# Per-head refill sequence on the sync queue: V loads, projection-part layout and the next Wk/Wq weight fetch

A Trainium2 kernel in raw Bass, reviewed for correctness before it was run.

## The reference

~~~python
import numpy as np
import jax
import jax.numpy as jnp
def _softmax(x, axis=-1):
    return jax.nn.softmax(x, axis=axis)
def _gelu(x):
    return jax.nn.gelu(x, approximate=True)
def _silu(x):
    return jax.nn.silu(x)
def _sigmoid(x):
    return jax.nn.sigmoid(x)
def _layernorm(x, axis=-1, eps=1e-05):
    m = jnp.mean(x, axis=axis, keepdims=True)
    v = jnp.var(x, axis=axis, keepdims=True)
    return (x - m) / jnp.sqrt(v + eps)
def _scatter_add(tgt, idx, src, axis=0):
    return tgt.at[idx].add(src)
def _segment_sum(src, seg, n):
    return jax.ops.segment_sum(src, seg, n)
kernel_name = 'mk_prb_d1_jaxref_r8_79e585'
def setup_inputs(seed: int=0):
    np.random.seed(seed)
    _w = jnp.asarray
    def _L0_attn_setup():
        import jax, jax.numpy as jnp
        import numpy as np
        B, S, E, H, D = (1, 256, 128, 16, 64)
        LAM_INIT = 0.8
        LN_EPS = 1e-05
        key = jax.random.key(seed)
        ks = jax.random.split(key, 6)
        w = 0.02
        return {'X': jax.random.normal(ks[0], (B, S, E), dtype=jnp.float32), 'Wq': jax.random.normal(ks[1], (H, E, 2 * D), dtype=jnp.float32) * w, 'bq': jnp.zeros((H, 2 * D), dtype=jnp.float32), 'Wk': jax.random.normal(ks[2], (H, E, 2 * D), dtype=jnp.float32) * w, 'bk': jnp.zeros((H, 2 * D), dtype=jnp.float32), 'Wv': jax.random.normal(ks[3], (H, E, D), dtype=jnp.float32) * w, 'bv': jnp.zeros((H, D), dtype=jnp.float32), 'Wo': jax.random.normal(ks[4], (H * D, E), dtype=jnp.float32) * w, 'bo': jnp.zeros((E,), dtype=jnp.float32), 'gamma': jnp.ones((E,), dtype=jnp.float32), 'beta': jnp.zeros((E,), dtype=jnp.float32), 'lam': jnp.float32(0.5)}
    _L0_attn_in = _L0_attn_setup()
    def _L0_ffn_setup():
        import jax, jax.numpy as jnp
        import numpy as np
        from jax import lax
        B, N, D, H, E, K = (16, 128, 128, 512, 8, 2)
        key = jax.random.key(seed)
        ks = jax.random.split(key, 12)
        s = 0.02
        return {'x': jax.random.normal(ks[0], (B, N, D), jnp.float32), 'alpha': jnp.asarray(0.9, jnp.float32), 'w_gate': jax.random.normal(ks[1], (D, E), jnp.float32) * s, 'b_gate': jnp.zeros((E,), jnp.float32), 'W1m': jax.random.normal(ks[2], (D, H), jnp.float32) * s, 'b1m': jnp.zeros((H,), jnp.float32), 'W2m': jax.random.normal(ks[3], (H, D), jnp.float32) * s, 'b2m': jnp.zeros((D,), jnp.float32), 'W1e': jax.random.normal(ks[4], (E, D, H), jnp.float32) * s, 'b1e': jnp.zeros((E, H), jnp.float32), 'W2e': jax.random.normal(ks[5], (E, H, D), jnp.float32) * s, 'b2e': jnp.zeros((E, D), jnp.float32)}
    _L0_ffn_in = _L0_ffn_setup()
    _d = {'L0_attn_X': _L0_attn_in['X'], 'L0_attn_Wq': _L0_attn_in['Wq'], 'L0_attn_bq': _L0_attn_in['bq'], 'L0_attn_Wk': _L0_attn_in['Wk'], 'L0_attn_bk': _L0_attn_in['bk'], 'L0_attn_Wv': _L0_attn_in['Wv'], 'L0_attn_bv': _L0_attn_in['bv'], 'L0_attn_Wo': _L0_attn_in['Wo'], 'L0_attn_bo': _L0_attn_in['bo'], 'L0_attn_gamma': _L0_attn_in['gamma'], 'L0_attn_beta': _L0_attn_in['beta'], 'L0_attn_lam': _L0_attn_in['lam'], 'L0_ffn_alpha': _L0_ffn_in['alpha'], 'L0_ffn_w_gate': _L0_ffn_in['w_gate'], 'L0_ffn_b_gate': _L0_ffn_in['b_gate'], 'L0_ffn_W1m': _L0_ffn_in['W1m'], 'L0_ffn_b1m': _L0_ffn_in['b1m'], 'L0_ffn_W2m': _L0_ffn_in['W2m'], 'L0_ffn_b2m': _L0_ffn_in['b2m'], 'L0_ffn_W1e': _L0_ffn_in['W1e'], 'L0_ffn_b1e': _L0_ffn_in['b1e'], 'L0_ffn_W2e': _L0_ffn_in['W2e'], 'L0_ffn_b2e': _L0_ffn_in['b2e']}
    _x0 = _d['L0_attn_X']
    _d['L0_attn_X'] = jax.random.normal(jax.random.fold_in(jax.random.key(seed), 1), (2, 1024, 128), dtype=_x0.dtype)
    del _x0
    return _d
def reference(L0_attn_X, L0_attn_Wq, L0_attn_bq, L0_attn_Wk, L0_attn_bk, L0_attn_Wv, L0_attn_bv, L0_attn_Wo, L0_attn_bo, L0_attn_gamma, L0_attn_beta, L0_attn_lam, L0_ffn_alpha, L0_ffn_w_gate, L0_ffn_b_gate, L0_ffn_W1m, L0_ffn_b1m, L0_ffn_W2m, L0_ffn_b2m, L0_ffn_W1e, L0_ffn_b1e, L0_ffn_W2e, L0_ffn_b2e):
    def _L0_attn_ref(X, Wq, bq, Wk, bk, Wv, bv, Wo, bo, gamma, beta, lam):
        import jax, jax.numpy as jnp
        import numpy as np
        B, S, E, H, D = (1, 256, 128, 16, 64)
        LAM_INIT = 0.8
        LN_EPS = 1e-05
        Q = jnp.einsum('bse,hec->bhsc', X, Wq) + bq[None, :, None, :]
        K = jnp.einsum('bse,hec->bhsc', X, Wk) + bk[None, :, None, :]
        V = jnp.einsum('bse,hed->bhsd', X, Wv) + bv[None, :, None, :]
        d = Wv.shape[-1]
        Q1, Q2 = (Q[..., :d], Q[..., d:])
        K1, K2 = (K[..., :d], K[..., d:])
        s = 1.0 / jnp.sqrt(jnp.float32(d))
        A1 = jnp.einsum('bhqd,bhkd->bhqk', Q1, K1) * s
        A2 = jnp.einsum('bhqd,bhkd->bhqk', Q2, K2) * s
        P = jax.nn.softmax(A1, axis=-1) - lam * jax.nn.softmax(A2, axis=-1)
        O = jnp.einsum('bhqk,bhkd->bhqd', P, V)
        Ocat = jnp.transpose(O, (0, 2, 1, 3)).reshape(O.shape[0], O.shape[2], -1)
        Y = Ocat @ Wo + bo
        mu = jnp.mean(Y, axis=-1, keepdims=True)
        var = jnp.var(Y, axis=-1, keepdims=True)
        Yn = (Y - mu) * jax.lax.rsqrt(var + LN_EPS) * gamma + beta
        return Yn * (1.0 - LAM_INIT)
    def _L0_ffn_ref(x, alpha, w_gate, b_gate, W1m, b1m, W2m, b2m, W1e, b1e, W2e, b2e):
        import jax, jax.numpy as jnp
        import numpy as np
        from jax import lax
        B, N, D, H, E, K = (16, 128, 128, 512, 8, 2)
        main = jax.nn.gelu(x @ W1m + b1m) @ W2m + b2m
        logits = jnp.mean(x, axis=1) @ w_gate + b_gate
        probs = jax.nn.softmax(logits, axis=-1)
        top_vals, top_idx = lax.top_k(probs, K)
        gate_w = top_vals / jnp.sum(top_vals, axis=-1, keepdims=True)
        W1g = W1e[top_idx]
        b1g = b1e[top_idx]
        W2g = W2e[top_idx]
        b2g = b2e[top_idx]
        h = jax.nn.gelu(jnp.einsum('bnd,bkdh->bknh', x, W1g) + b1g[:, :, None, :])
        eo = jnp.einsum('bknh,bkhd->bknd', h, W2g) + b2g[:, :, None, :]
        expert_out = jnp.einsum('bk,bknd->bnd', gate_w, eo)
        a = jnp.clip(alpha, 0.1, 1.0)
        return a * main + (1.0 - a) * expert_out
    x = L0_attn_X
    xn = _layernorm(x, axis=-1)
    x = x + _L0_attn_ref(xn, L0_attn_Wq, L0_attn_bq, L0_attn_Wk, L0_attn_bk, L0_attn_Wv, L0_attn_bv, L0_attn_Wo, L0_attn_bo, L0_attn_gamma, L0_attn_beta, L0_attn_lam) + _L0_ffn_ref(xn, L0_ffn_alpha, L0_ffn_w_gate, L0_ffn_b_gate, L0_ffn_W1m, L0_ffn_b1m, L0_ffn_W2m, L0_ffn_b2m, L0_ffn_W1e, L0_ffn_b1e, L0_ffn_W2e, L0_ffn_b2e)
    return x
_drawn_inputs = setup_inputs
def setup_inputs(seed=0):
    import zlib
    import numpy as np
    out = dict(_drawn_inputs(seed))
    spreads = {'L0_attn_bq': (0.0, 0.8),
     'L0_attn_bk': (0.0, 2.0),
     'L0_attn_bv': (0.0, 0.74),
     'L0_attn_bo': (0.0, 0.282),
     'L0_attn_gamma': (1.0, 0.2),
     'L0_attn_beta': (0.0, 0.471),
     'L0_ffn_b_gate': (0.0, 0.763),
     'L0_ffn_b1m': (0.0, 0.404),
     'L0_ffn_b2m': (0.0, 0.1),
     'L0_ffn_b1e': (0.0, 0.8),
     'L0_ffn_b2e': (0.0, 0.8)}
    factors = {'L0_attn_Wq': 8.0,
     'L0_attn_Wk': 8.0,
     'L0_attn_Wv': 8.0,
     'L0_ffn_w_gate': 8.0,
     'L0_ffn_W1e': 8.0,
     'L0_ffn_W2e': 8.0}
    for name, (base, spread) in spreads.items():
        noise = np.random.default_rng([zlib.crc32(name.encode()), seed]).standard_normal(out[name].shape)
        drawn = base * np.exp(spread * noise) if base else spread * noise
        out[name] = jnp.asarray(drawn.astype(out[name].dtype))
    for name, factor in factors.items():
        out[name] = (out[name] * factor).astype(out[name].dtype)
    return out
~~~

## The kernel before

This version passed the check below.

Parts that the change does not touch are left out, as marked.

~~~python
from contextlib import ExitStack
import concourse.bass as bass
from concourse import mybir
F32 = mybir.dt.float32
F32R = mybir.dt.float32r
U32 = mybir.dt.uint32
ALU = mybir.AluOpType
ACT = mybir.ActivationFunctionType
AX = mybir.AxisListType
P = 128
B, S, E = 2, 1024, 128
H, D = 16, 64
TOK = B * S
NT = TOK // P
TB = S // P
IT = B * H
STEPS = IT * TB
QB = 4
KC = S // P
HID, NEXP, TOPK = 512, 8, 2
HC = HID // P
SETS = 1 + B * TOPK
LAG = 3
BANK = 512
UNITS = B * (1 + TOPK) * HC
SET_STEPS = 4 + 2 * SETS + 4 * B
OUT_LAG = 3
GELU_LAG = 2
Z_BUFS = 4
SQRT_AT = 10
BODY = 2 * TB
PROJ_AT = (1, 3)
SPLIT_W_AT = 5
PART_DMAS = 12
LN_EPS = 1e-5
OUT_SCALE = 0.2
QK_SCALE = 0.125
GELU_A, GELU_C = 0.044715, 0.7978845608028654
def build(nc, X, Wq, bq, Wk, bk, Wv, bv, Wo, bo, gamma, beta, lam,
          alpha, w_gate, b_gate, W1m, b1m, W2m, b2m, W1e, b1e, W2e, b2e, out):
    v_scratch = nc.dram_tensor("v_scratch", (NT, P, H * D), F32, kind="Internal").ap()
    gate_scratch = nc.dram_tensor("gate_scratch", (1, B * TOPK), F32, kind="Internal").ap()
    with ExitStack() as ctx:
        def sb(name, cols, dt=F32):
            return ctx.enter_context(nc.sbuf_tensor(name, [P, cols], dt))
        def sem(name):
            return ctx.enter_context(nc.semaphore(name))
        x_all = sb("x_all", NT * E)
        x3 = x_all[:, :].rearrange("p (t e) -> p t e", e=E)
        xT_hi = sb("xT_hi", TOK, F32R)
        xT_lo = sb("xT_lo", TOK, F32R)
        y_acc = sb("y_acc", NT * E)
        y3 = y_acc[:, :].rearrange("p (t e) -> p t e", e=E)
        wo_dup = sb("wo_dup", H * E)
        wo3 = wo_dup[:, :].rearrange("p (h e) -> p h e", e=E)
        work = sb("work", 8192)
        pt = sb("pt", 8192)
        q_st = sb("q_st", 2 * 2 * S, F32R)
        k_hi = sb("k_hi", 2 * 2 * S, F32R)
        k_lo = sb("k_lo", 2 * 2 * S, F32R)
        v_h = sb("v_h", 2 * KC * D)
        p_mix = sb("p_mix", 4 * S)
        o_t = sb("o_t", 2 * BANK)
        ident = sb("ident", P)
        w1_raw = sb("w1_raw", SETS * HID)
        w2 = sb("w2", SETS * HC * E)
        wqk_raw = sb("wqk_raw", 2 * P)
        wqk_hi = sb("wqk_hi", 2 * P, F32R)
        wqk_lo = sb("wqk_lo", 2 * P, F32R)
        qk_bias = sb("qk_bias", 4 * H)
        bk_in, bq_in = qk_bias[:, 0:H], qk_bias[:, H:2 * H]
        bias_of = qk_bias[:, 2 * H:4 * H]
        b1_col = sb("b1_col", SETS * HC)
        b2_bc = sb("b2_bc", SETS * E)
        gb_bc = sb("gb_bc", 3 * E)
        small = sb("small", 512)
        top_idx = sb("top_idx", 8, U32)
        sum_x, mean_x, var_x = (small[:, i * NT:(i + 1) * NT] for i in range(3))
        std_x, rstd_x, tmp_x = (small[:, i * NT:(i + 1) * NT] for i in range(3, 6))
        rowsum = small[:, 96:100]
        mean_tok = small[:, 100:102]
        lam_neg = small[:, 102:103]
        a_mix = small[:, 103:104]
        a_rest = small[:, 104:105]
        coef = small[:, 105:105 + SETS]
        coef_half = small[:, 110:110 + SETS]
        gates = small[:, 116:120]
        logit, prob = small[0:B, 120:128], small[0:B, 128:136]
        lg_max, lg_sum = small[0:B, 136:137], small[0:B, 137:138]
        top8 = small[0:B, 138:146]
        gate_w = small[0:B, 146:148]
        bg_bc = small[0:B, 148:156]
        neg_max = small[:, 160:164]
        l_sum = small[:, 164:172]
        l1_neg = small[:, 172:174]
        l_inv = small[:, 176:176 + 32]
        wg = small[:, 208:216]
        lam_in = small[:, 216:217]
        al_in = small[:, 217:218]
        bias_now = [small[:, 238 + 2 * i:240 + 2 * i] for i in range(2)]
        zero, eighth = small[:, 242:243], small[:, 243:244]
        part_hi, part_lo = ([work[:, (i + j) * S:(i + j + 1) * S] for i in (0, 2)] for j in range(2))
        e2_buf = work[:, 4 * S:8 * S]
        pt4 = pt[:, :].rearrange("p (n c q) -> p n c q", n=2, c=KC)
        qs4 = q_st[:, :].rearrange("p (n s t) -> p n s t", n=2, s=2)
        kh4 = k_hi[:, :].rearrange("p (n s t) -> p n s t", n=2, s=2)
        kl4 = k_lo[:, :].rearrange("p (n s t) -> p n s t", n=2, s=2)
        vh4 = v_h[:, :].rearrange("p (n c d) -> p n c d", n=2, c=KC)
        bv_bc = o_t[:, :]
        wv_raw = w1_raw[:, 0:H * D]
        wv_hi, wv_lo = k_hi[:, 2 * S:2 * S + H * D], k_lo[:, 2 * S:2 * S + H * D]
        v_st = pt[:, :].rearrange("p (t n) -> p t n", t=TB)
        w1_hi, w1_lo = ([t[:, i * HID:(i + 1) * HID] for i in range(SETS - 1)] for t in (q_st, k_hi))
        w1_hi.append(k_lo[:, 0:HID])
        w1_lo.append(k_lo[:, HID:2 * HID])
        hidden = [pt[:, i * S:(i + 1) * S] for i in range(4)]
        z_buf = [work[:, i * S:(i + 1) * S] for i in range(Z_BUFS)]
        t_buf = [work[:, (4 + i) * S:(5 + i) * S] for i in range(Z_BUFS)]
        y_sq = pt[:, 4 * S:6 * S].rearrange("p (t e) -> p t e", e=E)
        w1r3 = w1_raw[:, :].rearrange("p (s n) -> p s n", s=SETS)
        w24 = w2[:, :].rearrange("p (s c e) -> p s c e", s=SETS, c=HC)
        ps = ctx.enter_context(nc.psum_tensor("ps", [P, 8 * BANK], F32))
        slot = [ps[:, i * S:(i + 1) * S] for i in range(3)]
        pt_ps = ps[:, 6 * BANK:7 * BANK]
        o_ps = ps[:, 7 * BANK:8 * BANK]
        x_loaded = [sem(f"x_loaded{b}") for b in range(B)]
        small_loaded, bias_loaded = sem("small_loaded"), sem("bias_loaded")
        wv_loaded, wo_loaded, experts_loaded = sem("wv_loaded"), sem("wo_loaded"), sem("experts_loaded")
        id_ready, ln_step, sqrt_done = sem("id_ready"), sem("ln_step"), sem("sqrt_done")
        xn_ready, xt_ps, xt_hi, xt_lo = sem("xn_ready"), sem("xt_ps"), sem("xt_hi"), sem("xt_lo")
        wv_split, v_mm, v_evac = sem("wv_split"), sem("v_mm"), sem("v_evac")
        v_stored = [sem(f"v_stored{i}") for i in range(TB)]
        route, route_mm, route_act = sem("route"), sem("route_mm"), sem("route_act")
        gates_out, gates_in, set_step = sem("gates_out"), sem("gates_in"), sem("set_step")
        bias_table, bias_ready = sem("bias_table"), sem("bias_ready")
        w_loaded, w_split, proj_mm = sem("w_loaded"), sem("w_split"), sem("proj_mm")
        hi_done, lo_done, parts_loaded = sem("hi_done"), sem("lo_done"), sem("parts_loaded")
        v_loaded = [sem(f"v_loaded{i}") for i in range(2)]
        s_ready, max_done, exp_done = sem("s_ready"), sem("max_done"), sem("exp_done")
        recip_done = sem("recip_done")
        scaled, mix_done = sem("scaled"), sem("mix_done")
        pt_ready, pt_evac = sem("pt_ready"), sem("pt_evac")
        pv_done, o_evac, y_mm, y_evac = sem("pv_done"), sem("o_evac"), sem("y_mm"), sem("y_evac")
        w1_split, h_mm, z_done = sem("w1_split"), sem("h_mm"), sem("z_done")
        cubic, arg_done = sem("cubic"), sem("arg_done")
        tanh_done, h_done, out_mm, f_out = sem("tanh_done"), sem("h_done"), sem("out_mm"), sem("f_out")
        y_started, lny, lny_sqrt = sem("y_started"), sem("lny"), sem("lny_sqrt")
        stored = sem("stored")
        def after(eng, s, count):
            if not isinstance(count, int) or count > 0:
                eng.wait_ge(s, count)
        def now(g, k, lag=0):
            return not isinstance(g, int) or 0 <= g * BODY + k - lag < STEPS
        def attention(eng, step, lag, beside=None):
            for k in range(BODY):
                step(0, k)
            with eng.Fori(1, STEPS // BODY - 1) as g:
                for k in range(BODY):
                    step(g, k)
            for k in range(BODY):
                step(STEPS // BODY - 1, k)
            for k in range(lag):
                step(STEPS // BODY, k)
                if beside:
                    beside(k)
        TILES = []
        for k in range(BODY):
            TILES += [(k, 0), (k, 1)] + [(k, "proj")] * (k % TB in PROJ_AT)
        SLOT = {tile: n % 3 for n, tile in enumerate(TILES)}
        assert len(TILES) % 3 == 0
        def slot_free(g, tile):
            n = TILES.index(tile) - 3
            g, (k, what) = (g, TILES[n]) if n >= 0 else (g - 1, TILES[n])
            if isinstance(g, int) and (g < 0 or (what == "proj" and not now(g, k, -TB))):
                return None
            if what == "proj":
                return lo_done, 2 * (2 * g + k // TB) + 3 + PROJ_AT.index(k % TB)
            return exp_done, 2 * (g * BODY + k) + what + 1
        block = ctx.enter_context(nc.Block())
        @block.sync
        def _(sp):
            xv = X.rearrange("b (t p) e -> p (b t) e", p=P)
            for b in range(B):
                sp.dma_start(x3[:, b * TB:(b + 1) * TB, :], xv[:, b * TB:(b + 1) * TB, :]).then_inc(x_loaded[b], 16)
            sp.dma_start(wv_raw.rearrange("p (h d) -> p h d", h=H), Wv.rearrange("h e d -> e h d"))\
                .then_inc(wv_loaded, 16)
            sp.dma_start(bv_bc, bv.rearrange("h d -> (h d)").partition_broadcast(P)).then_inc(bias_loaded, 16)
            for i, v in enumerate((gamma, beta, bo)):
                sp.dma_start(gb_bc[:, i * E:(i + 1) * E], v.partition_broadcast(P)).then_inc(bias_loaded, 16)
            for half in range(2):
                sp.dma_start(wo3[half * D:(half + 1) * D, :, :], Wo.rearrange("(h d) e -> d h e", d=D))\
                    .then_inc(wo_loaded, 16)
            def load_set(s_, w1, b1, w2_, b2):
                sp.dma_start(w1r3[:, s_, :], w1).then_inc(experts_loaded, 16)
                sp.dma_start(w24[:, s_, :, :], w2_.rearrange("(c p) e -> p c e", p=P)).then_inc(experts_loaded, 16)
                sp.dma_start(b1_col[:, s_ * HC:(s_ + 1) * HC], b1).then_inc(experts_loaded, 16)
                sp.dma_start(b2_bc[:, s_ * E:(s_ + 1) * E], b2.partition_broadcast(P)).then_inc(experts_loaded, 16)
            sp.wait_ge(wv_split, 2)
            load_set(0, W1m, b1m, W2m, b2m)
            def lay_out(par, w):
                for s_ in range(2):
                    src = slice(s_ * D, (s_ + 1) * D)
                    for part, kept in ((part_hi[w], kh4), (part_lo[w], kl4)):
                        if w == 0:
                            halves = ((kept, 0), (kept, 1))
                        else:
                            halves = ((qs4, 0 if kept is kh4 else 1),)
                        for dst, half in halves:
                            sp.dma_start(dst[half * D:(half + 1) * D, par, s_, :].bitcast(F32), part[src, :])\
                                .then_inc(parts_loaded, 16)
            def load_v(b, h, par):
                sp.dma_start(v_h[:, par * KC * D:(par + 1) * KC * D].rearrange("p (c d) -> p c d", d=D),
                             v_scratch.rearrange("(b c) p (h d) -> b h p c d", b=B, d=D)
                             [bass.ds(b, 1), bass.ds(h, 1), :, :, :].rearrange("o u p c d -> (o u p) c d"))\
                    .then_inc(v_loaded[par], 16)
            def load_w(h):
                for w, src in enumerate((Wk, Wq)):
                    sp.dma_start(wqk_raw[:, w * P:(w + 1) * P],
                                 src[bass.ds(h, 1), :, :].rearrange("o e c -> (o e) c")).then_inc(w_loaded, 16)
            for w in range(2):
                sp.wait_ge(lo_done, w + 1)
                lay_out(0, w)
            sp.wait_ge(w_split, 3)
            load_w(1)
            for i in range(NT):
                sp.wait_ge(v_evac, 2 * i + 2)
                sp.dma_start(v_scratch[i, :, :], v_st[:, i % TB, :]).then_inc(v_stored[i % TB], 16)
            sp.wait_ge(w_split, 6)
            load_w(2)
            sp.wait_ge(route, 14)
            sp.dma_start(gate_scratch.rearrange("o (b k) -> (o b) k", b=B), gate_w).then_inc(gates_out, 16)
            for b in range(B):
                for c in range(TOPK):
                    e = sp.value_load(top_idx[b:b + 1, c:c + 1], min_val=0, max_val=NEXP - 1)
                    load_set(1 + TOPK * b + c, W1e[bass.ds(e, 1), :, :].rearrange("o a n -> (o a) n"),
                             b1e[bass.ds(e, 1), :, :].rearrange("o p c -> (o p) c"),
                             W2e[bass.ds(e, 1), :, :].rearrange("o n e -> (o n) e"),
                             b2e[bass.ds(e, 1), :].rearrange("o n -> (o n)"))
            sp.wait_ge(gates_out, 16)
            sp.dma_start(gates, gate_scratch.rearrange("o n -> (o n)").partition_broadcast(P))\
                .then_inc(gates_in, 16)
            for v in v_stored:
                sp.wait_ge(v, 16 * B)
            load_v(0, 0, 0)
            def prepare(b, n, par):
                after(sp, pv_done, 2 * n - 2)
                load_v(b, n - b * H, par)
                after(sp, s_ready, 2 * TB * (n - 1))
                for w in range(2):
                    sp.wait_ge(lo_done, 2 * n + 1 + w)
                    lay_out(par, w)
                if isinstance(n, int) and n + 2 >= IT:
                    return
                sp.wait_ge(w_split, 3 * (n + 2))
                load_w((n + 2) % H if isinstance(n, int) else n + 2 - b * H)
            prepare(0, 1, 1)
            for b in range(B):
                with sp.Fori(b * H // 2 + (b == 0), (b + 1) * H // 2 - 1) as g:
                    for par in range(2):
                        prepare(b, 2 * g + par, par)
                for par in range(2):
                    prepare(b, (b + 1) * H - 2 + par, par)
            ov = out.rearrange("b (t p) e -> p (b t) e", p=P)
            for i in range(NT // 4):
                sp.wait_ge(f_out, i + 1)
                sp.dma_start(ov[:, 4 * i:4 * i + 4, :], y3[:, 4 * i:4 * i + 4, :]).then_inc(stored, 16)
            sp.wait_ge(stored, 16 * NT // 4)
        @block.gpsimd
        def _(pool):
            pool.memset(ident[:, :], 0.0).then_inc(id_ready, 1)
            pool.wait_ge(id_ready, 1)
            pool.affine_select(out=ident[:, :], in_=ident[:, :], compare_op=ALU.not_equal, fill=1.0,
                               base=0, pattern=[[-1, P]], channel_multiplier=1).then_inc(id_ready, 1)
            pool.dma_start(wg, w_gate).then_inc(small_loaded, 16)
            pool.dma_start(bg_bc, b_gate.partition_broadcast(B)).then_inc(small_loaded, 16)
            pool.dma_start(lam_in, lam.partition_broadcast(P)).then_inc(small_loaded, 16)
            pool.dma_start(al_in, alpha.partition_broadcast(P)).then_inc(small_loaded, 16)
            pool.memset(zero, 0.0).then_inc(id_ready, 1)
            pool.memset(eighth, QK_SCALE).then_inc(id_ready, 1)
            pool.wait_ge(wv_loaded, 16)
            pool.tensor_copy(wv_hi, wv_raw).then_inc(wv_split, 1)
            pool.wait_ge(wv_split, 1)
            pool.tensor_tensor(wv_lo, wv_raw, wv_hi.bitcast(F32), ALU.subtract).then_inc(wv_split, 1)
            def split_w(n):
                pool.wait_ge(w_loaded, 32 * (n + 1))
                pool.tensor_tensor(wqk_raw[:, P:2 * P], wqk_raw[:, P:2 * P], eighth.to_broadcast([P, P]), ALU.mult)\
                    .then_inc(w_split, 1)
                after(pool, proj_mm, 2 * n)
                pool.wait_ge(w_split, 3 * n + 1)
                pool.tensor_tensor(wqk_hi[:, :], wqk_raw[:, :], zero.to_broadcast([P, 2 * P]), ALU.subtract)\
                    .then_inc(w_split, 1)
                pool.wait_ge(w_split, 3 * n + 2)
                pool.tensor_tensor(wqk_lo[:, :], wqk_raw[:, :], wqk_hi[:, :].bitcast(F32), ALU.subtract)\
                    .then_inc(w_split, 1)
            def start_y():
                pool.wait_ge(bias_loaded, 96)
                pool.tensor_copy(y3, gb_bc[:, 2 * E:3 * E].unsqueeze(1).to_broadcast([P, NT, E]))\
                    .then_inc(y_started, 1)
            bias = b2_bc[:, :].rearrange("p (s e) -> p s e", s=SETS)
            def set_weights():
                pool.wait_ge(gates_in, 16)
                pool.tensor_scalar(coef[:, 1:SETS], gates, a_rest, None, ALU.mult).then_inc(set_step, 1)
                pool.tensor_copy(coef[:, 0:1], a_mix).then_inc(set_step, 1)
                pool.wait_ge(set_step, 2)
                pool.tensor_scalar(coef_half, coef, 0.5, None, ALU.mult).then_inc(set_step, 1)
                pool.tensor_scalar(gb_bc[:, 0:2 * E], gb_bc[:, 0:2 * E], OUT_SCALE, None, ALU.mult)\
                    .then_inc(set_step, 1)
                pool.wait_ge(experts_loaded, 64 * SETS)
                for s_ in range(SETS):
                    pool.tensor_scalar(bias[:, s_, :], bias[:, s_, :], coef[:, s_:s_ + 1], None, ALU.mult)\
                        .then_inc(set_step, 1)
            def add_biases(b):
                done = 4 + SETS + 4 * b
                first = bias[:, 1 + TOPK * b, :]
                for v in (bias[:, 2 + TOPK * b, :], bias[:, 0, :], gb_bc[:, E:2 * E]):
                    pool.wait_ge(set_step, done)
                    pool.tensor_tensor(first, first, v, ALU.add).then_inc(set_step, 1)
                    done += 1
                pool.wait_ge(set_step, done)
                xb = x3[:, b * TB:(b + 1) * TB, :]
                pool.tensor_tensor(xb, xb, first.unsqueeze(1).to_broadcast([P, TB, E]), ALU.add)\
                    .then_inc(set_step, 1)
            def scale_w2(s_):
                part = w2[:, s_ * HC * E:(s_ + 1) * HC * E]
                pool.tensor_scalar(part, part, coef_half[:, s_:s_ + 1], None, ALU.mult).then_inc(set_step, 1)
            pool.wait_ge(id_ready, 4)
            split_w(0)
            start_y()
            split_w(1)
            def step(g, k):
                n = g * BODY + k
                if now(g, k, 1):
                    e1 = p_mix[:, (k - 1) % 4 * S:((k - 1) % 4 + 1) * S]
                    e2 = e2_buf[:, (k - 1) % 4 * S:((k - 1) % 4 + 1) * S]
                    pool.wait_ge(scaled, n)
                    pool.tensor_tensor(e1, e1, e2, ALU.add).then_inc(mix_done, 1)
                if k % TB == SPLIT_W_AT and now(g, k, -2 * TB):
                    split_w(g * 2 + k // TB + 2)
                if isinstance(g, int) and g == 0:
                    if k == 6:
                        set_weights()
                    if 7 <= k < 7 + B:
                        add_biases(k - 7)
                    if 7 + B <= k < 7 + B + SETS:
                        scale_w2(k - 7 - B)
                s_ = k - TB - 1
                if isinstance(g, int) and g == STEPS // BODY - 1 and 0 <= s_ < SETS:
                    pool.wait_ge(s_ready, 2 * TB * (IT - 1))
                    pool.tensor_tensor(w1_hi[s_], w1r3[:, s_, :], zero.to_broadcast([P, HID]), ALU.subtract)\
                        .then_inc(w1_split, 1)
                    pool.wait_ge(w1_split, 2 * s_ + 1)
                    pool.tensor_tensor(w1_lo[s_], w1r3[:, s_, :], w1_hi[s_].bitcast(F32), ALU.subtract)\
                        .then_inc(w1_split, 1)
            attention(pool, step, 1)
            for u in range(UNITS):
                z, t = z_buf[u % Z_BUFS], t_buf[u % Z_BUFS]
                pool.wait_ge(cubic, u + 1)
                pool.tensor_tensor(t, t, z, ALU.mult).then_inc(arg_done, 1)
        @block.tensor
        def _(pe):
            pe.wait_ge(id_ready, 2)
            for i in range(NT):
                if i % 8 == 0:
                    pe.wait_ge(xn_ready, i // 8 + 1)
                mm = pe.transpose(ps[:, i * P:(i + 1) * P], p_mix[:, i * E:(i + 1) * E], ident[:, :])
                if i % 4 == 3:
                    mm.then_inc(xt_ps, 1)
            def proj(n, w, into):
                t0 = n // H * S
                pe.wait_ge(w_split, 3 * n + 3)
                for j, (wt, a) in enumerate(((wqk_hi, xT_hi), (wqk_lo, xT_hi), (wqk_hi, xT_lo))):
                    for half in range(2):
                        mm = pe.matmul(into[:, half * BANK:(half + 1) * BANK], wt[:, w * P:(w + 1) * P],
                                       a[:, bass.ds(t0 + half * BANK, BANK)], start=j == 0, stop=j == 2)
                mm.then_inc(proj_mm, 1)
            pe.wait_ge(xt_lo, 4)
            for w in range(2):
                proj(0, w, slot[w])
            pe.wait_ge(route, 2)
            pe.wait_ge(small_loaded, 64)
            pe.matmul(o_ps[0:B, 0:NEXP], mean_tok, wg, start=True, stop=True).then_inc(route_mm, 1)
            pe.wait_ge(wv_split, 2)
            for i in range(NT):
                for hv in range(2):
                    u = 2 * i + hv
                    bank = 4 + u % 4
                    if u == 3:
                        pe.wait_ge(route, 3)
                    after(pe, v_evac, u - 3)
                    for j, (a, w) in enumerate(((xT_hi, wv_hi), (xT_lo, wv_hi), (xT_hi, wv_lo))):
                        mm = pe.matmul(ps[:, bank * BANK:(bank + 1) * BANK], a[:, i * P:(i + 1) * P],
                                       w[:, hv * BANK:(hv + 1) * BANK], start=j == 0, stop=j == 2)
                    mm.then_inc(v_mm, 1)
            pe.wait_ge(lo_done, 2)
            pe.wait_ge(v_evac, 2 * NT)
            def scores(g, k, s):
                tile = (k, s)
                free = slot_free(g, tile)
                if free:
                    pe.wait_ge(*free)
                par, q0 = k // TB, (k % TB) * P
                for j, kk in enumerate((kh4, kl4)):
                    for half in range(2):
                        cols = slice(half * BANK, (half + 1) * BANK)
                        mm = pe.matmul(slot[SLOT[tile]][:, cols], qs4[:, par, s, q0:q0 + P], kk[:, par, s, cols],
                                       start=j == 0, stop=j == 1)
                mm.then_inc(s_ready, 1)
            def turn(g, k, half):
                n = g * BODY + k - LAG
                if half == 0:
                    pe.wait_ge(mix_done, n + 1)
                after(pe, pt_evac, 2 * n + half)
                for c in range(4):
                    col = (k - LAG) % 4 * S + (half * 4 + c) * P
                    mm = pe.transpose(pt_ps[:, c * P:(c + 1) * P], p_mix[:, col:col + P], ident[:, :])
                mm.then_inc(pt_ready, 1)
            def pv(g, kb, c0):
                blk = g * (BODY // QB) + kb
                if c0 == 0:
                    pe.wait_ge(pt_evac, 2 * QB * (blk + 1))
                    after(pe, y_evac, blk)
                    if kb % 2 == 0:
                        pe.wait_ge(v_loaded[kb // 2], 16 * (g + 1))
                for c in (c0, c0 + 1):
                    half = c % 2
                    mm = pe.matmul(o_ps[half * D:(half + 1) * D, :], vh4[:, (kb // 2) % 2, c, :],
                                   pt4[:, kb % 2, c, :], start=c < 2, stop=c >= KC - 2,
                                   skip_group_check=True)
                if c0 == KC - 2:
                    mm.then_inc(pv_done, 1)
            def out_proj(g, kb):
                head = (g * 2 + kb // 2 - 1) % H
                pe.wait_ge(o_evac, g * (BODY // QB) + kb - 1)
                for t in range(QB):
                    col = (kb % 2) * BANK + t * P
                    mm = pe.matmul(o_ps[:, t * E:(t + 1) * E], o_t[:, col:col + P],
                                   wo_dup[:, bass.ds(head * E, E)], start=True, stop=True, skip_group_check=True)
                mm.then_inc(y_mm, 1)
            def step(g, k):
                kb, j = divmod(k, QB)
                if now(g, k):
                    if k % TB == 0:
                        pe.wait_ge(parts_loaded, 16 * PART_DMAS * (g * 2 + k // TB + 1))
                    scores(g, k, 0)
                if now(g, k, LAG):
                    turn(g, k, 0)
                if j == 1 and now(g, k - j, 2 * QB):
                    out_proj(g, kb)
                if j == 3 and now(g, k - j, QB):
                    pv(g, kb - 1, 0)
                if j == 0 and now(g, k, 2 * QB):
                    pv(g, kb - 2, 4)
                if now(g, k):
                    scores(g, k, 1)
                if now(g, k, LAG):
# ... lines 456 to 465 left out
            def hidden_mm(u):
                b, i = divmod(u, (1 + TOPK) * HC)
                f, c = divmod(i, HC)
                set_ = 0 if f == 0 else TOPK * b + f
                after(pe, z_done, u - 2)
                for j, (w, a) in enumerate(((w1_hi, xT_hi), (w1_lo, xT_hi), (w1_hi, xT_lo))):
                    for half in range(2):
# ... lines 473 to 477 left out
            def output_mm(u):
# ... lines 479 to 481 left out
                if i == 0:
                    after(pe, f_out, 2 * b)
                for t in range(TB):
                    out_ps = ps[:, 6 * BANK + t * E:6 * BANK + (t + 1) * E]
                    mm = pe.matmul(out_ps, hidden[u % 4][:, t * P:(t + 1) * P],
                                   w24[:, 0 if f == 0 else TOPK * b + f, c, :],
                                   start=i == 0 and t % 4 == 0, stop=i == (1 + TOPK) * HC - 1,
                                   skip_group_check=True)
# ... lines 490 to 507 left out
        def _(act):
# ... lines 509 to 524 left out
            act.wait_ge(bias_table, 2)
            def next_bias(n, par):
                act.activation(bias_now[par], bias_of[:, bass.ds(n % H * 2, 2)], ACT.Copy).then_inc(bias_ready, 1)
            def high_part(n, par, w, tile):
                act.wait_ge(bias_ready, n + 1)
                after(act, parts_loaded, 16 * PART_DMAS * n)
                act.wait_ge(proj_mm, 2 * n + 1 + w)
                act.activation(part_hi[w].bitcast(F32R), tile, ACT.Identity, bias=bias_now[par][:, w:w + 1],
                               scale=1.0).then_inc(hi_done, 1)
            next_bias(0, 0)
# ... lines 535 to 538 left out
            def exps(g, k, s):
                n = g * BODY + k
                act.wait_ge(max_done, 2 * n + s + 1)
                if s == 0:
                    after(act, pt_ready, 2 * (n - 3))
                else:
                    after(act, mix_done, n - 3)
                m, l = (k % 2) * 2 + s, (k % 4) * 2 + s
                act.activation((p_mix, e2_buf)[s][:, k % 4 * S:(k % 4 + 1) * S], slot[SLOT[k, s]], ACT.Exp,
                               bias=neg_max[:, m:m + 1], scale=1.0, accum_out=l_sum[:, l:l + 1])\
                    .then_inc(exp_done, 1)
            def evac_pt(g, k, half):
                kb, j = divmod(k - LAG, QB)
                if half == 0 and isinstance(g, int) and g * BODY + k == LAG:
                    for v in v_stored:
                        act.wait_ge(v, 16 * B)
                if half == 0 and j == 0:
                    after(act, pv_done, g * (BODY // QB) + kb - 1)
                act.wait_ge(pt_ready, 2 * (g * BODY + k - LAG) + half + 1)
                act.activation(pt4[:, kb % 2, half * 4:half * 4 + 4, j * P:(j + 1) * P],
                               pt_ps.rearrange("p (c q) -> p c q", c=4), ACT.Copy).then_inc(pt_evac, 1)
            def step(g, k):
# ... lines 561 to 570 left out
                if now(g, k):
                    exps(g, k, 1)
                n, par = g * 2 + k // TB + 1, (k // TB + 1) % 2
                if k % TB == 0 and now(g, k, -TB):
                    next_bias(n, par)
                if k % TB in PROJ_AT and now(g, k, -TB):
                    high_part(n, par, PROJ_AT.index(k % TB), slot[SLOT[k, "proj"]])
            def gelu(u):
                if u == SQRT_AT:
                    act.wait_ge(lny, 10)
                    act.activation(std_x, var_x, ACT.Sqrt).then_inc(lny_sqrt, 1)
                if u < UNITS:
                    b, i = divmod(u, (1 + TOPK) * HC)
                    f, c = divmod(i, HC)
                    col = (0 if f == 0 else TOPK * b + f) * HC + c
                    z, t = z_buf[u % Z_BUFS], t_buf[u % Z_BUFS]
                    act.wait_ge(h_mm, u + 1)
                    if u < Z_BUFS:
                        act.wait_ge(mix_done, STEPS - Z_BUFS + u + 1)
                    after(act, h_done, u - Z_BUFS + 1)
                    act.activation(z, slot[u % 3], ACT.Identity, bias=b1_col[:, col:col + 1], scale=1.0)
                    act.activation(t, slot[u % 3], ACT.Square, bias=b1_col[:, col:col + 1], scale=1.0)\
# ... lines 593 to 606 left out
        def _(dve):
# ... lines 608 to 649 left out
            dve.tensor_scalar(mean_tok, mean_tok, 1.0 / S, None, ALU.mult).then_inc(route, 1)
            def low_part(n, par, w, tile):
                dve.wait_ge(hi_done, 2 * n + 1 + w)
                dve.scalar_tensor_tensor(out=part_lo[w].bitcast(F32R), in0=tile, scalar=bias_now[par][:, w:w + 1],
                                         in1=part_hi[w], op0=ALU.add, op1=ALU.subtract).then_inc(lo_done, 1)
            def evac_v(first, end):
                for u in range(first, end):
# ... lines 657 to 659 left out
                    if hv == 0:
                        after(dve, v_stored[i % TB], 16 * (i // TB))
                    dve.tensor_tensor(v_st[:, i % TB, hv * BANK:(hv + 1) * BANK],
                                      ps[:, bank * BANK:(bank + 1) * BANK],
# ... lines 664 to 689 left out
            def row_max(g, k, s):
                m = (k % 2) * 2 + s
                dve.wait_ge(s_ready, 2 * (g * BODY + k) + s + 1)
                dve.tensor_reduce(neg_max[:, m:m + 1], slot[SLOT[k, s]], AX.X, ALU.max, negate=True)\
                    .then_inc(max_done, 1)
            def step(g, k):
# ... lines 696 to 715 left out
                if j == 1 and now(g, k - j, 2 * QB):
                    if isinstance(g, int) and g == 0 and kb == 2:
                        dve.wait_ge(y_started, 1)
                    dve.wait_ge(y_mm, g * (BODY // QB) + kb - 1)
# ... lines 720 to 770 left out
            def network(u):
# ... lines 772 to 775 left out
                if GELU_LAG <= u < UNITS + GELU_LAG:
                    v = u - GELU_LAG
                    z, t = z_buf[v % Z_BUFS], t_buf[v % Z_BUFS]
                    dve.wait_ge(tanh_done, v + 1)
                    after(dve, out_mm, v - 3)
                    dve.scalar_tensor_tensor(out=hidden[v % 4], in0=t, scalar=1.0, in1=z,
                                             op0=ALU.add, op1=ALU.mult).then_inc(h_done, 1)
# ... lines 783 to 797 left out
_INS = ["L0_attn_X", "L0_attn_Wq", "L0_attn_bq", "L0_attn_Wk", "L0_attn_bk", "L0_attn_Wv", "L0_attn_bv",
# ... lines 799 to 801 left out
def kernel(**inputs):
# ... lines 803 to 807 left out
    for name in _INS:
# ... lines 809 to 815 left out
        args.append(nc.dram_tensor(f"in_{name}", a.shape, mybir.dt.from_np(a.dtype), kind="ExternalInput").ap())
    args.append(nc.dram_tensor("out", (B, S, E), F32, kind="ExternalOutput").ap())
# ... lines 818 to 821 left out
~~~

## The change

The change tidies `prepare`, the routine that stages the data of head `n` while head `n - 1` is in its attention steps. It computes the head indices once at the top and spells out the two layout phases for K and Q. It drops the `s_ready` wait, which the `lo_done` wait already covers through the tensor engine's program order. The weight fetch for head `n + 2` stays behind a `w_split` threshold, now written as a flat linear expression in `n`, so that `wqk_raw` is overwritten only after it has been consumed.

~~~diff
--- before.py
+++ after.py
@@ -242,18 +242,19 @@
             for v in v_stored:
                 sp.wait_ge(v, 16 * B)
             load_v(0, 0, 0)
             def prepare(b, n, par):
+                h, next_h = n - b * H, (n + 2) % H if isinstance(n, int) else n + 2 - b * H
                 after(sp, pv_done, 2 * n - 2)
-                load_v(b, n - b * H, par)
-                after(sp, s_ready, 2 * TB * (n - 1))
-                for w in range(2):
-                    sp.wait_ge(lo_done, 2 * n + 1 + w)
-                    lay_out(par, w)
+                load_v(b, h, par)
+                sp.wait_ge(lo_done, 2 * n + 1)
+                lay_out(par, 0)
+                sp.wait_ge(lo_done, 2 * n + 2)
+                lay_out(par, 1)
                 if isinstance(n, int) and n + 2 >= IT:
                     return
-                sp.wait_ge(w_split, 3 * (n + 2))
-                load_w((n + 2) % H if isinstance(n, int) else n + 2 - b * H)
+                sp.wait_ge(w_split, 3 * n + 9)
+                load_w(next_h)
             prepare(0, 1, 1)
             for b in range(B):
                 with sp.Fori(b * H // 2 + (b == 0), (b + 1) * H // 2 - 1) as g:
                     for par in range(2):
~~~

## The check

The check is the build for the chip, then a run in the instruction-level simulator with its race detector on. The run must end, and the outputs must be finite and agree with the reference within bounds. The ways it can end:

A. it passes
B. a data race: two accesses to the same memory (SBUF, PSUM or DRAM) that nothing orders, a PSUM bank conflict among them
C. a semaphore race: a wait that different increments can meet, or an increment or clear that is not ordered with a wait and can change what the wait sees
D. deadlock or hang: instructions wait on each other for ever, whether the build finds the cycle, the simulator stops, or the run times out
E. NaN or inf turns up in an output or on the way
F. wrong values: finite, but they differ from the reference by more than the check allows
G. a read of memory that was never written or still holds another tile's data, or an access out of bounds
H. the build refuses the kernel: no space, an operand or instruction that the hardware rules do not allow, or a check of the builder such as low-precision accumulation
I. the chip stops the program with an error

## The review, before the run

The diff touches only `prepare` on the sync queue. It makes three changes: one wait goes away, one threshold changes, and the index arithmetic moves up.

**`w_split` against `w_loaded` (least trusted).** `load_w` adds 32 to `w_loaded`. `split_w(n)` on gpsimd first runs `pool.wait_ge(w_loaded, 32 * (n + 1))` and then adds exactly 3 to `w_split`. So `w_split` is 3(m+1) once `split_w(m)` is complete. All gpsimd code is shown, and nothing else there increments it.

`load_w(n+2)` overwrites the single-buffered `wqk_raw`, whose last reader is `split_w(n+1)`. The right threshold is therefore 3(n+2) = 3n+6. The two fetches outside `prepare` follow this rule: `sp.wait_ge(w_split, 3)` before `load_w(1)`, and 6 before `load_w(2)`.

The new line is `sp.wait_ge(w_split, 3 * n + 9)`, which equals 3(n+3). It asks for `split_w(n+2)` to be complete, and that split consumes the very load issued on the next line.

Numbers for the first call, `prepare(0, 1, 1)`:
- Loads 0, 1 and 2 have been issued, so `w_loaded` tops out at 96. Load 0 lies in the omitted part, and its 32 is implied by `split_w(0)`.
- `split_w(0)` and `split_w(1)` run before attention. `split_w(2)` runs at g=0, k=5. `w_split` reaches 9.
- SP waits for 12. The old code waited for 9.
- gpsimd reaches `split_w(3)` at g=0, k=13 and waits for `w_loaded` 128.
- The 128 needs `load_w(3)`, which stands behind SP's wait for 12. The 12 needs the three increments of `split_w(3)`.

That is a cycle with no other source for either semaphore. The rest follows: with gpsimd stopped, `mix_done` stops, PE blocks in `turn`, and the scalar and vector engines drain behind it.

**Is that wait really reached?** At n=1, `after(sp, pv_done, 0)` emits nothing. `lo_done` 3 and 4 come from the head-1 projections at k=1 and k=3, which need only `w_split` 6. Both layouts are issued, 8 + 4 = 12 DMAs, matching `PART_DMAS`. PE's `parts_loaded` wait at k=8 is therefore met and the second head starts. The head-2 projections need `w_split` 9, which is also met. SP then stands at 12.

**Dropped `s_ready` wait.** `lay_out` for head n writes the parity half of `k_hi`, `k_lo` and `q_st` that the scores of head n-2 read. `lo_done` 2n+1 follows `hi_done`, which follows `proj_mm` 2n+1. PE issues that projection at step k=1 of head n-1, after every score of head n-2. The Trainium skill's TensorE page says matmuls complete in program order, so the dropped wait was implied. At n=1 the old count was 0 and emitted no wait. The first call is thus unaffected, and no later call is reached.

**`v_h` reuse.** The line `after(sp, pv_done, 2 * n - 2)` is kept. Two PV blocks per head make 2(n-1), which covers head n-2. Safe.

**`part_hi`/`part_lo`.** `high_part` still waits for `parts_loaded` 192·n before overwriting. The order K then Q, each behind its own `lo_done` count, is the same as in the old loop. Safe.

**wv overlay in parity 1 of `k_hi`/`k_lo`.** The V matmuls precede the head-1 projection on PE, so `lo_done` 3 orders the overwrite. Unchanged.

**Indices.** The conditional binds only to `next_h`. For integer n it is `(n + 2) % H`, so 14 gives 0 and 15 gives 1. In the loops `n + 2 - b * H` stays within 4..15 for b=0 and 2..15 for b=1. Head `h` is unchanged. The early return at n=30 and 31 still skips the fetch.

**Dtypes, shapes, PSUM and numerics.** Untouched by the diff.

A race would need a later trip of `prepare`, and wrong values would need the run to end. Neither happens.

Chances: A 1%, B 1%, C 1%, D 95%, E 0.3%, F 0.7%, G 0.4%, H 0.4%, I 0.2%.

Forecast: D.

## The result

The version deadlocked.

~~~text
DeadlockException: Deadlock detected!
simulate(): machine quiescent with 8 timeline(s) still parked — deadlock:
  core 0 I-247: parked on SemWait { wait: SyncWait { sync_type: semaphore, id: 134, ant_name: Some("w_split"), wait_mode: sem_ge_imm, wait_value: Some(12), wait_reg: None }, receive_overhead_ns: 0 }
  core 0 I-3158: parked on SemWait { wait: SyncWait { sync_type: semaphore, id: 147, ant_name: Some("pt_ready"), wait_mode: sem_ge_reg, wait_value: None, wait_reg: Some("Activation_tmp_3155") }, receive_overhead_ns: 8 }
  core 0 I-4213: parked on SemWait { wait: SyncWait { sync_type: semaphore, id: 141, ant_name: Some("s_ready"), wait_mode: sem_ge_reg, wait_value: None, wait_reg: Some("DVE_tmp_4210") }, receive_overhead_ns: 7 }
  core 0 I-5076: parked on SemWait { wait: SyncWait { sync_type: semaphore, id: 138, ant_name: Some("parts_loaded"), wait_mode: sem_ge_reg, wait_value: None, wait_reg: Some("PE_tmp_1394") }, receive_overhead_ns: 12 }
  core 0 I-5112: parked on DeviceAcquire { device: Engine { engine: Activation, component: WAIT_STAGE }, role: OTHER, parts: DeviceParts { mask: 65535, mode: 0 } }
  core 0 I-5136: parked on DeviceAcquire { device: Engine { engine: DVE, component: WAIT_STAGE }, role: OTHER, parts: DeviceParts { mask: 65535, mode: 0 } }
  core 0 I-621: parked on SemWait { wait: SyncWait { sync_type: semaphore, id: 133, ant_name: Some("w_loaded"), wait_mode: sem_ge_imm, wait_value: Some(128), wait_reg: None }, receive_overhead_ns: 35 }
  core 0 I-623: parked on DeviceAcquire { device: Engine { engine: Pool, component: WAIT_STAGE }, role: OTHER, parts: DeviceParts { mask: 65535, mode: 0 } }
  Core 0: SP waits for PL, PL waits for SP.
  The program has branches, so an instruction said to be still to come may never run.
  Core 0: SP is stuck at I-247 (DMACopy, kernel.py:218): w_split (Sem134) is 9 and must be >= 12. PL I-621 (TensorTensor, kernel.py:287) would add 1, but PL is stuck at it; 8 more instructions would add to it.
  Core 0: PL is stuck at I-621 (TensorTensor, kernel.py:287): w_loaded (Sem133) is 96 and must be >= 128. SP I-247 (DMACopy, kernel.py:218) would add 16, but SP is stuck at it; 13 more instructions would add to it.
  Core 0: ACT is stuck at I-3158 (Activation, kernel.py:559): pt_ready (Sem147) is 26 and must be >= 27. PE I-1425 (Matmult, kernel.py:416) would add 1, but comes 10 instructions after I-5076, where PE is stuck; 69 more instructions would add to it.
[cut]
~~~

## The repair

A later version passed the same check. Against the failing version:

~~~diff
--- before.py
+++ after.py
@@ -246,19 +246,19 @@
                 h, next_h = n - b * H, (n + 2) % H if isinstance(n, int) else n + 2 - b * H
                 after(sp, pv_done, 2 * n - 2)
                 load_v(b, h, par)
                 sp.wait_ge(lo_done, 2 * n + 1)
                 lay_out(par, 0)
                 sp.wait_ge(lo_done, 2 * n + 2)
                 lay_out(par, 1)
                 if isinstance(n, int) and n + 2 >= IT:
                     return
-                sp.wait_ge(w_split, 3 * n + 9)
+                sp.wait_ge(w_split, 3 * n + 6)
                 load_w(next_h)
             prepare(0, 1, 1)
             for b in range(B):
                 with sp.Fori(b * H // 2 + (b == 0), (b + 1) * H // 2 - 1) as g:
                     for par in range(2):
                         prepare(b, 2 * g + par, par)
                 for par in range(2):
                     prepare(b, (b + 1) * H - 2 + par, par)
             ov = out.rearrange("b (t p) e -> p (b t) e", p=P)
~~~

## Why

**The fault.** The cause is one threshold in `prepare`, placed directly in front of the fetch it guards:

`sp.wait_ge(w_split, 3 * n + 9)`
`load_w(next_h)`

Each `split_w(m)` on gpsimd starts with `pool.wait_ge(w_loaded, 32 * (n + 1))` and adds 3 to `w_split`, so `w_split` is 3(m+1) once `split_w(m)` is complete. The expression 3n+9 equals 3((n+2)+1), so it demands that `split_w(n+2)` be complete. That split consumes the two DMAs of `load_w(n+2)`, which are the next thing SP would issue. The line asks for the result of a load before issuing the load.

**Code order, sync queue.** Three fetches have been issued: the first in a part left out, then `load_w(1)` behind `w_split` 3, and `load_w(2)` behind `w_split` 6. Each adds 32, so `w_loaded` is 96. Later comes `prepare(0, 1, 1)`, whose wait with n = 1 is for 12. Only after it stands the fetch for head 3.

**Code order, gpsimd.** `split_w(0)` and `split_w(1)` come before `attention`. In `step`, `k % TB == SPLIT_W_AT` holds at k = 5 and k = 13, giving `split_w(2)` and `split_w(3)` in the first body. Three splits make `w_split` 9. `split_w(3)` waits for `w_loaded` 128, and its three increments stand behind that wait.

SP thus waits for 12, which only `split_w(3)` can supply. Gpsimd waits for 128, which only SP's next fetch can supply. The tool reports these numbers: `w_split (Sem134) is 9 and must be >= 12` at I-247, and `w_loaded (Sem133) is 96 and must be >= 128` at I-621. It sums them up as `SP waits for PL, PL waits for SP`.

**The other parked engines.** `pt_ready` is 26, which is two halves for each of 13 turns, so the turns for blocks 0 to 12 are done. The last of them belongs to k = 15. The next body opens with k = 0, where PE first waits for `parts_loaded` of 16 · 12 · 3 = 576. Only heads 0 and 1 have been laid out, giving 384, because `prepare` for head 2 stands behind SP's blocked wait. That agrees with PE being parked on `parts_loaded`. ACT needs 27, the first half of turn 13, which PE issues after that wait. DVE waits for `s_ready`, whose next increment also follows it on PE.

**The repair.** The only changed line is `sp.wait_ge(w_split, 3 * n + 6)`. It asks for `split_w(n+1)`, the last reader of `wqk_raw` before the overwrite. For n = 1 that is 9, the value already reached in the failing run. It cures the fault and does not merely silence the check. The third increment of a split comes from the last subtraction that reads `wqk_raw`, so the buffer is still protected, and no split is asked for before its own load.

**What has nothing to do with it.** The repaired version keeps the missing `s_ready` wait, the written-out layout phases and the index line with `next_h`, and it passes. Those edits did not cause the failure and the check does not object to them.

**Not settled.** The report is cut, and the register-held wait values of PE and DVE are not printed; for ACT the value 27 is. The 576 is computed from the code.

## On a chip

The fault would hang a chip as well: each engine waits for a semaphore that only the other's blocked instructions can raise, whatever the timing. This rests on the code's own counts and on the Trainium skill's page "Debugging Trainium Hangs", which lists unsatisfiable semaphore waits among the usual causes of a kernel-level hang. No chip run is shown.

## The review in hindsight

The review was right in letter and cause. The deciding step was to turn the threshold into a count of completed splits: "equals 3(n+3). It asks for `split_w(n+2)` to be complete, and that split consumes the very load issued on the next line." It then checked that the wait is reached and gave 12 against 9 and 128 against 96, which the tool printed.

It also closed the dropped `s_ready` wait correctly by following `lo_done` back through `hi_done` and `proj_mm` to PE's program order. The repaired version, which passes without that wait, agrees.

One flaw lies in the aftermath: "with gpsimd stopped, `mix_done` stops, PE blocks in `turn`". The run has PE parked on `parts_loaded`. When gpsimd stops in `split_w(3)` at k = 13, it has already issued the mix of block 12, so `mix_done` can reach 13. That satisfies the turn of block 12 at k = 15. At the next step PE's `step` places `pe.wait_ge(parts_loaded, ...)` before `scores` and `turn`. SP cannot lay out head 2, so PE stops there first. Following SP's own later duties, and not only gpsimd's, would have shown it. The forecast does not depend on this.

## What to carry to other kernels

When a wait threshold is rewritten as a flat expression, translate it back into "which call must have finished" and ask whether that call needs something issued after the wait. For a single-buffered refill, check that the wait covers every access to the old contents and does not ask for the consumer of the new ones. Compare the formula with unrolled instances nearby: here `load_w(1)` behind 3 and `load_w(2)` behind 6 give the pattern that 3n+9 breaks and 3n+6 keeps.
